# A change to a kernel

A Trainium2 kernel in raw Bass. Each change is traced through the code before it is run; then its result is given, and at the end why.

## The inputs

From the reference program:

~~~python
kernel_name = 'mk_conv_preact_d4_conv_nchw128_c5f77c'
~~~

The reference program's inputs, by name, type and shape:

~~~text
x: float32 [8, 128, 56, 56]
L0_conv_W_qkv: float32 [128, 384]
L0_conv_b_qkv: float32 [384]
L0_conv_lepe_w: float32 [128, 1, 3, 3]
L0_conv_lepe_b: float32 [128]
L0_conv_W_o: float32 [128, 128]
L0_conv_b_o: float32 [128]
L1_conv_gamma: float32 [128]
L1_conv_beta: float32 [128]
L1_conv_w_in: float32 [256, 128]
L1_conv_b_in: float32 [256]
L1_conv_w_ih: float32 [512, 256]
L1_conv_b_ih: float32 [512]
L1_conv_w_hh: float32 [512, 512]
L1_conv_b_hh: float32 [512]
L1_conv_w_out: float32 [128, 512]
L1_conv_b_out: float32 [128]
L2_conv_w3: float32 [128, 128, 3, 3]
L2_conv_w1: float32 [128, 128]
L2_conv_b: float32 [128, 128]
L3_conv_w1: float32 [128, 128, 3, 3]
L3_conv_w2: float32 [128, 128, 3, 3]
L3_conv_gamma1: float32 [128]
L3_conv_beta1: float32 [128]
L3_conv_mean1: float32 [128]
L3_conv_var1: float32 [128]
L3_conv_gamma2: float32 [128]
L3_conv_beta2: float32 [128]
L3_conv_mean2: float32 [128]
L3_conv_var2: float32 [128]
~~~

## The kernel

This version passes the check below. Parts that the changes do not touch are left out, as marked.

~~~python
import concourse.bass as bass
from concourse import mybir
from contextlib import ExitStack
F32 = mybir.dt.float32
F32R = mybir.dt.float32r
U32 = mybir.dt.uint32
ACT = mybir.ActivationFunctionType
ALU = mybir.AluOpType
AXX = mybir.AxisListType.X
B, C, H, W = 8, 128, 56, 56
HW = H * W
ROWS = 8
BLK = ROWS * W
NBLK = H // ROWS
GROUP = 4
GN_EPS = 1e-5
NWIN = 7
WIN = H // NWIN
P2 = NWIN * NWIN
W2 = WIN * WIN
HEADS = 8
HD = C // HEADS
TOPK = 4
KEYS = TOPK * W2
PAIRS = HEADS // 2
# ... lines 26 to 28 left out
SEG = 16
L = HW // SEG
WARM = 64
COLS = B * SEG
# ... lines 33 to 40 left out
IN_DVE = 12
# ... lines 42 to 53 left out
def rnn(nc, mk, a, X, bank, A, Bb, gn_tensor, gn_vector, gn_scalar, x1_dram, s_gd, s_mvw, passed):
    CH = 2 * COLS
    with ExitStack() as ctx:
        sb, _, sem = mk(ctx)
# ... lines 58 to 101 left out
        def pre_product(pe, P, q):
# ... lines 103 to 105 left out
            for i in range(NI):
                ins = split_product(pe, bank[4 + q][:, i * CH:(i + 1) * CH], [w[:, i * 128:(i + 1) * 128] for w in pin],
                                    x, True, True)
            ins.then_inc(s_pre, 1)
        def y_product(pe, Y, q):
            pe.wait_ge(s_yd, Y + 1)
            pe.wait_ge(s_sp, Y * 2 + 6)
            for k in range(NH):
                ins = split_product(pe, bank[6 + q][:, 0:CH], [w[:, k, :] for w in pout],
                                    [v[:, 2 * q:2 * q + 2, k, :] for v in hp], k == 0, k == NH - 1)
            ins.then_inc(s_y, 1)
        def tensor_pair(pe, P, q, y=None, more=True, seed=None):
# ... lines 118 to 125 left out
            for tt in range(2):
                prev = (2 * q + tt - 1) % 4
                for m in range(NH):
                    for k in range(NH):
                        if tt == 1 and m == 0:
                            pe.wait_ge(s_h, P * 8 + 4 + k + 1)
                        ins = pe.matmul(bank[m][:, tt * COLS:(tt + 1) * COLS], w_hh[:, k, m * 128:(m + 1) * 128],
                                        h[:, prev, k, :], start=False, stop=(k == NH - 1),
                                        skip_group_check=(tt == 1))
                    ins.then_inc(s_g, 1)
# ... lines 136 to 166 left out
        def normalise(dve, P, q, tok):
            dve.wait_ge(s_xa, P + 1)
            dve.tensor_tensor(xa[:], xcols(tok), A2[:].rearrange("p n s -> p (n s)").unsqueeze(1)
                              .to_broadcast([C, 2, COLS]), ALU.mult).then_inc(s_xm, 1)
            dve.wait_ge(s_xm, P * 3 + 1)
            dve.tensor_tensor(xa[:], xa[:], B2[:].rearrange("p n s -> p (n s)").unsqueeze(1)
                              .to_broadcast([C, 2, COLS]), ALU.add).then_inc(s_xm, 1)
# ... lines 174 to 178 left out
        def shrink(dve, P, q):
            dve.wait_ge(s_inp, P + 2)
            dve.wait_ge(s_tz, P * 2 + 2)
            for i in range(NI):
                dve.scalar_tensor_tensor(inp[:, i, :], bank[4 + q][:, i * CH:(i + 1) * CH], b_in[:, i:i + 1],
                                         tz[:, q, i, :], ALU.add, ALU.subtract).then_inc(s_i32, 1)
# ... lines 185 to 189 left out
        def add_y(dve, Y, q, tok):
            dve.wait_ge(s_y, Y + 1)
            dve.scalar_tensor_tensor(xcols(tok), bank[6 + q][:, 0:CH].rearrange("p (t c) -> p t c", t=2), vecs[:, 2:3],
                                     xcols(tok), ALU.add, ALU.add).then_inc(s_yd, 1)
# ... lines 194 to 279 left out
        with nc.Block() as block:
# ... lines 281 to 297 left out
            def _(pool):
                pool.sem_inc(s_g, 16)
                pool.sem_inc(s_pre, 2)
                pool.sem_inc(s_inp, 2)
                pool.sem_inc(s_xa, 1)
                pool.sem_inc(s_yd, 2)
                pool.sem_inc(s_sp, 4)
# ... lines 305 to 332 left out
            def _(dve):
# ... lines 334 to 337 left out
                def link(ins):
                    n_bn[0] += 1
                    ins.then_inc(s_bn, 1)
# ... lines 341 to 373 left out
                for k in range(NH):
                    ins = dve.tensor_tensor(d4[:, k], hs[:, 3, k, :, 0:SEG - 1], st4[:, k, :, 1:SEG], ALU.subtract)
                ins.then_inc(s_ver, 1)
                dve.wait_ge(s_ver, 1)
                dve.tensor_tensor(d, d, d, ALU.mult).then_inc(s_ver, 1)
# ... lines 379 to 413 left out
def split_product(pe, ps, w, x, first, last):
    pe.matmul(ps, w[0], x[0], start=first, stop=False)
    pe.matmul(ps, w[0], x[1], start=False, stop=False)
    return pe.matmul(ps, w[1], x[0], start=False, stop=last)
# ... lines 418 to 425 left out
def masked_conv(nc, mk, a, X, bank, A, Bb, gn_tensor, gn_vector, gn_scalar, s_gd, bn, s_bst, s_mvw,
                image_stats, xblk, passed):
    with ExitStack() as ctx:
        sb, _, sem = mk(ctx)
# ... lines 430 to 439 left out
        s_hi, s_pad, s_cv, s_ev = sem("pad_hi_ready"), sem("pad_ready"), sem("conv_product"), sem("conv_added")
        with nc.Block() as block:
# ... lines 442 to 447 left out
            def _(pool):
                pool.sem_inc(s_cv, 15)
                pool.sem_inc(s_ev, 8)
                pool.sem_inc(s_pad, 2)
# ... lines 452 to 479 left out
            def _(dve):
                gn_vector(dve, 1)
                dve.wait_ge(s_w, 80)
                dve.tensor_tensor(w3[:], w3[:], on[:].unsqueeze(1).to_broadcast([C, 9, C]), ALU.mult).then_inc(s_wr, 1)
                dve.tensor_tensor(w1[:], w1[:], off[:], ALU.mult).then_inc(s_wr, 1)
                dve.wait_ge(s_wr, 2)
                dve.tensor_tensor(w3[:, 4, :], w3[:, 4, :], w1[:], ALU.add).then_inc(s_wr, 1)
                dve.tensor_reduce(bsum[:], b2[:], AXX, ALU.add).then_inc(s_wr, 1)
# ... lines 488 to 491 left out
                with dve.Fori(0, B) as n:
                    dve.wait_ge(s_mvw, n + 2 * B)
                    for b in range(NBLK):
                        dve.wait_ge(s_cv, n * NBLK + b + 16)
                        dve.scalar_tensor_tensor(xblk(n, b), bank[b][:, 0:BLK], bsum[:], xblk(n, b), ALU.add, ALU.add)\
                            .then_inc(s_ev, 1)
                        dve.wait_ge(s_ev, n * NBLK + b + 9)
                        passed(dve)
                        ins = dve.bn_stats(bn[:, b, :], xblk(n, b))
                    ins.then_inc(s_bst, 1)
                    image_stats(dve, n, n + B)
            @block.tensor
            def _(pe):
                gn_tensor(pe, 1)
                pe.wait_ge(s_wr, 6)
                with pe.Fori(0, B // 2) as g:
                    for u in range(2):
                        n = g * 2 + u
                        for b in range(NBLK):
                            pe.wait_ge(s_pad, n * NBLK + pad_blocks(b) + 3)
                            pe.wait_ge(s_ev, n * NBLK + b + 2)
                            for k in range(9):
                                dy, dx = divmod(k, 3)
                                at = (slice(None), u, slice(b * ROWS + dy, b * ROWS + dy + ROWS), slice(dx, dx + W))
                                ins = split_product(pe, bank[b][:, 0:BLK], (w_hi[:, k, :], w_lo[:, k, :]),
                                                    (p_hi[at], p_lo[at]), k == 0, k == 8)
                            ins.then_inc(s_cv, 1)
def conv_pair(nc, mk, a, X, bank, A, Bb, gn_tensor, gn_vector, gn_scalar, xblk, passed, s_gd, out):
    with ExitStack() as ctx:
        sb, _, sem = mk(ctx)
# ... lines 522 to 540 left out
        with nc.Block() as block:
# ... lines 542 to 553 left out
            def _(pool):
                pool.sem_inc(s_c1, 8)
                pool.sem_inc(s_c2, 15)
                pool.sem_inc(s_m, 8)
                pool.sem_inc(s_r, 8)
                pool.sem_inc(s_rl, 2)
                pool.sem_inc(s_add, 2)
                pool.sem_inc(s_pz, 2)
# ... lines 562 to 584 left out
            def _(act):
# ... lines 586 to 600 left out
                def image(n, more):
                    for b in range(NBLK):
                        act.wait_ge(s_c1, n * NBLK + b + 9)
                        act.wait_ge(s_m, n * NBLK + b + (7 if b else 8))
                        act.activation(mr[:, b % 2, :], bank[b][:, 0:BLK], ACT.Relu, bias=tv[:, 0:1], scale=sv[:, 0:1])
                        act.activation(pm[0][:, 1 + b * ROWS:1 + (b + 1) * ROWS, 1:1 + W],
                                       bank[b][:, 0:BLK].rearrange("p (r c) -> p r c", c=W), ACT.Relu,
                                       bias=tv[:, 0:1], scale=sv[:, 0:1]).then_inc(s_mr, 1)
                    for b in range(NBLK):
                        act.wait_ge(s_r, n * NBLK + b + 9)
                        act.activation(res[:, b % 2, :], res[:, b % 2, :], ACT.Relu, bias=tv[:, 1:2]).then_inc(s_rl, 1)
                        if more:
                            z_block(n + 1, b)
# ... lines 614 to 617 left out
            def _(dve):
                gn_vector(dve, 2)
                dve.wait_ge(s_w, 160)
                dve.tensor_scalar(tmp[:], v4[:, :, 3], BN_EPS, None, ALU.add).then_inc(s_k, 1)
                dve.wait_ge(s_kr, 1)
                rsqrt_vector(dve, root[:], tmp[:], sv[:], s_k, 1)
                dve.tensor_tensor(sv[:], root[:], v4[:, :, 0], ALU.mult).then_inc(s_k, 1)
                dve.wait_ge(s_k, 7)
                dve.tensor_tensor(tmp[:], sv[:], v4[:, :, 2], ALU.mult).then_inc(s_k, 1)
# ... lines 627 to 629 left out
                def add_x(n, b):
                    dve.wait_ge(s_rl, n * NBLK + b + 3)
                    dve.tensor_tensor(xblk(n, b), xblk(n, b), res[:, b % 2, :], ALU.add).then_inc(s_add, 1)
# ... lines 633 to 636 left out
                with dve.Fori(0, B) as n:
                    for b in range(NBLK):
# ... lines 639 to 641 left out
                        at = (slice(None), slice(1 + b * ROWS, 1 + (b + 1) * ROWS), slice(1, 1 + W))
                        dve.scalar_tensor_tensor(rb, bank[b][:, 0:BLK].rearrange("p (r c) -> p r c", c=W), sv[:, 1:2],
                                                 pz[0][at].bitcast(F32), ALU.mult, ALU.add).then_inc(s_r1, 1)
                        dve.wait_ge(s_r1, n * NBLK + b + 1)
                        dve.tensor_tensor(rb, rb, pz[1][at].bitcast(F32), ALU.add).then_inc(s_r, 1)
# ... lines 647 to 650 left out
            def _(pe):
                gn_tensor(pe, 2)
                pe.wait_ge(s_k, 11)
                def conv(b, i, src):
                    for k in range(9):
                        dy, dx = divmod(k, 3)
                        at = (slice(None), slice(b * ROWS + dy, b * ROWS + dy + ROWS), slice(dx, dx + W))
                        ins = split_product(pe, bank[b][:, 0:BLK], (w_hi[i][:, k, :], w_lo[i][:, k, :]),
# ... lines 659 to 669 left out
def program(nc, a, out, last_stage=4):
    root = ExitStack()
    with root:
        def mk(ctx):
            def sb(n, s, d=F32):
                return ctx.enter_context(nc.sbuf_tensor(n, s, d))
            def ps(n, s, d=F32):
                return ctx.enter_context(nc.psum_tensor(n, s, d))
            def sem(n):
                return ctx.enter_context(nc.semaphore(n))
            return sb, ps, sem
        sb, psm, sem = mk(root)
# ... lines 682 to 688 left out
        bank = [psm(f"bank{i}", [128, 512]) for i in range(8)]
        t = {k: sb(k, [C, B]) for k in ("gn_gm", "gn_d", "gn_v")}
        t["group4"] = sb("group4", [C, C])
# ... lines 692 to 694 left out
        bn = sb("bn", [C, NBLK, 6])
        mv1 = sb("mv1", [C, 2])
        gm, gd, gv, group4 = t["gn_gm"], t["gn_d"], t["gn_v"], t["group4"]
# ... lines 698 to 700 left out
        s_bst = sem("block_stats")
        s_mvw = sem("image_stats")
        def passed(e):
            e.sem_inc(s_passed, 1)
        def gn_tensor(e, g):
            e.wait_ge(s_mvw, B * (g + 1))
            e.wait_ge(s_w4, 16)
            e.matmul(bank[7][:, 0:B], group4[:], mv[:, :, 0], start=True, stop=True).then_inc(s_gp, 1)
            e.wait_ge(s_gd, GN_DVE * g + 4)
            e.matmul(bank[7][:, 0:B], group4[:], gv[:], start=True, stop=True).then_inc(s_gp, 1)
        def gn_vector(e, g):
# ... lines 712 to 718 left out
            e.tensor_tensor(gv[:], gd[:], gd[:], ALU.mult).then_inc(s_gd, 1)
            e.wait_ge(s_gd, d0 + 3)
            e.tensor_tensor(gv[:], gv[:], mv[:, :, 1], ALU.add).then_inc(s_gd, 1)
            e.wait_ge(s_gp, GN_PE * g + 2)
            e.tensor_scalar(gv[:], bank[7][:, 0:B], GN_EPS, None, ALU.add).then_inc(s_gd, 1)
            e.wait_ge(s_root, g + 1)
            rsqrt_vector(e, A[:], gv[:], gd[:], s_gd, d0 + 5)
            e.scalar_tensor_tensor(Bb[:], gm[:], -1.0, A[:], ALU.mult, ALU.mult).then_inc(s_gd, 1)
# ... lines 727 to 730 left out
        def image_stats(e, n, done):
            e.wait_ge(s_bst, done + 1)
            passed(e)
            e.bn_aggr(mv1[:], bn[:].rearrange("p b s -> p (b s)")).then_inc(s_mv1, 1)
            e.wait_ge(s_mv1, done + 1)
            e.tensor_copy(mv[:, bass.ds(n, 1), :], mv1[:].unsqueeze(1)).then_inc(s_mvw, 1)
        def xblk(n, b):
            return X[:, bass.ds(PAD + n * HW + b * BLK, BLK)]
        with ExitStack() as c0:
            sb, _, sem = mk(c0)
            s_ldx = [sem("first_image_loaded"), sem("images_loaded")]
            s_ib, s_ia = sem("input_block_stats"), sem("input_aggregated")
            s_id, s_ip, s_ir = sem("input_norm_vector"), sem("input_norm_tensor"), sem("input_norm_root")
            bni, inorm = sb("bn_in", [C, NBLK, 6]), sb("input_norm", [C, 6])
            mi = inorm[:, 0:2]
            im, iv, ir, it = (inorm[:, i:i + 1] for i in range(2, 6))
# ... lines 747 to 756 left out
            s_row = sem("routes_ready")
            s_kg, s_Q, s_vg = sem("keys_gathered"), sem("queries_spread"), [sem(f"values_gathered{i}") for i in range(3)]
            s_S = sem("scores_product")
            s_mx, s_ex, s_rd = sem("score_max"), sem("exp_done"), sem("sum_reciprocal")
            s_nP, s_nF = sem("probs_normalised"), sem("first_probs_normalised")
# ... lines 762 to 767 stand in the diff
            w_o = sb("w_o", [C, C])
            lw = sb("lw", [C, 9])
            w_tap = [sb(f"w_tap_{k}", [C, 9, C], F32R) for k in ("hi", "lo")]
            vec = sb("vec", [C, 6])
            cb = sb("cb", [C, 2])
# ... lines 773 to 777 left out
            oT = sb("oT", [C, HW])
            vpad = [sb(f"vpad_{k}", [C, H + 2, W + 2], F32R) for k in ("hi", "lo")]
# ... lines 780 to 787 left out
            kg = sb("kg", [C, 2, KEYS])
            vg = sb("vg", [C, 3, 2, C])
            Pr = sb("Pr", [C, 2, PAIRS, KEYS])
            PT = sb("PT", [C, 2, PAIRS * 2 * C])
            xb = PT[:, 0, 0:2 * BLK].rearrange("p (s k) -> p s k", s=2)
            nmx = sb("nmx", [C, 2, PAIRS])
            den = sb("den", [C, 2, PAIRS])
            rden = sb("rden", [C, 2, PAIRS])
# ... lines 796 to 829 stand in the diff
            def input_scale(dve, m):
                d0 = m * IN_DVE
                dve.wait_ge(s_ir, m + 1)
                rsqrt_vector(dve, ir, iv, it, s_id, d0 + 4)
                dve.scalar_tensor_tensor(it, im, -1.0, ir, ALU.mult, ALU.mult).then_inc(s_id, 1)
                dve.tensor_copy(A[:, bass.ds(m, 1)], ir).then_inc(s_id, 1)
                dve.wait_ge(s_id, d0 + 11)
                dve.tensor_copy(Bb[:, bass.ds(m, 1)], it).then_inc(s_id, 1)
            def following(n):
                return nc.s_assert_within(n + 1, 1, B - 1, skip_runtime_bounds_check_because="n < B - 1 here")
# ... lines 840 to 842 left out
            with nc.Block() as block:
                @block.sync
                def _(sp):
                    sp.dma_start(group4[:], a["group4"]).then_inc(s_w4, 16)
                    sp.dma_start(X[:, PAD:PAD + HW], x_in[0]).then_inc(s_ldx[0], 16)
                    for dst, src in ((w_qkv[:], a["w_qkv"]), (w_o[:], a["w_o"]), (lw[:], a["lepe_w"]),
# ... lines 849 to 853 left out
                    for n in range(1, B):
                        sp.dma_start(X[:, PAD + n * HW:PAD + (n + 1) * HW], x_in[n]).then_inc(s_ldx[1], 16)
                    with sp.Fori(0, B) as n:
                        for b in range(NBLK):
                            sp.wait_ge(s_V, n * NBLK + b + 2)
                            passed(sp)
                            sp.dma_start(v_dram[bass.ds(n * P2 + b * NWIN, 6)].rearrange("(i u) k c -> (u k) i c", u=2),
                                         vst[:, b % 2, 0:3, :]).then_inc(s_vst[b % 2], 16)
                            sp.dma_start(v_dram[bass.ds(n * P2 + b * NWIN + 6, 1)].rearrange("u k c -> (u k) c"),
                                         vst[0:64, b % 2, 3, :]).then_inc(s_vst[b % 2], 16)
                        sp.wait_ge(s_tk, n * 3 + 4)
                        passed(sp)
                        sp.wait_ge(s_kg, (n * P2) + 1)
                        passed(sp)
                        sp.wait_ge(s_Tc, (n * P2) * 2 + 1)
                        passed(sp)
                        sp.dma_start(row[0:1, :], ix[:, 0:TOPK]).then_inc(s_row, 16)
                        sp.wait_ge(s_vst[0], n * (STORED * 4) + STORED * 4 + 16)
                        passed(sp)
                        sp.wait_ge(s_vst[1], n * (STORED * 3) + STORED * 3 + 16)
                        passed(sp)
                        sp.wait_ge(s_row, n * 16 + 32)
                        passed(sp)
                        sp.wait_ge(s_O, n * P2 + 3)
                        passed(sp)
                        def gather(w, slot):
                            idx = routes(sp, w)
                            sp.wait_ge(s_O, n * P2 + w + 1)
                            passed(sp)
                            for r in range(TOPK - 1):
                                fetch(sp, idx[r] + n * P2, r, slot)
                        with sp.Fori(0, P2 // 3) as k:
# ... lines 886 to 892 stand in the diff
                    sp.wait_ge(s_bak, 16 * B)
                @block.gpsimd
                def _(pool):
                    pool.memset(X[:, 0:PAD], 0.0).then_inc(s_padz, 1)
                    for k in range(2):
                        zero_border(pool, vpad[k][:].unsqueeze(1), s_padz)
# ... lines 899 to 905 stand in the diff
                    pool.sem_inc(s_vst[1], 16)
                    pool.sem_inc(s_row, 16)
                    pool.wait_ge(s_cst, 21)
                    with pool.Fori(0, B) as n:
                        pool.wait_ge(s_row, n * 16 + 32)
                        pool.wait_ge(s_q, n * NBLK + NBLK)
                        pool.wait_ge(s_k, n * NBLK + NBLK)
                        passed(pool)
                        def window(w, par):
                            pool.wait_ge(s_S, (n * P2 + w) * PAIRS)
                            passed(pool)
                            for r, i in enumerate(routes(pool, w)):
                                ins = pool.tensor_copy(kg[:, par, r * W2:(r + 1) * W2], kT[:, bass.ds(i * W2, W2)])
                            ins.then_inc(s_kg, 1)
                            pool.tensor_tensor(Qs[:, par, :].rearrange("p (h k) -> p h k", h=2),
                                               qT[:, bass.ds(w * W2, W2)].unsqueeze(1).to_broadcast([C, 2, W2]),
                                               hmask[:], ALU.mult).then_inc(s_Q, 1)
# ... lines 923 to 932 stand in the diff
                            window(k * 2 + 2, 0)
                            norm_first(k * 2, 0)
                            window(k * 2 + 3, 1)
                            norm_first(k * 2 + 1, 1)
                        window(P2 - 1, 0)
# ... lines 938 to 940 left out
                    pool.wait_ge(s_S, (B * P2 + 1) * PAIRS)
                @block.scalar
                def _(act):
                    def evac_act(act, n, b):
                        par = b % 2
                        act.wait_ge(s_pq, n * NBLK + b + 1)
                        act.wait_ge(s_Q, n * P2 + 1)
                        act.activation(qT[:, b * BLK:(b + 1) * BLK], bank[4 * par][:, 0:BLK], ACT.Identity,
                                       bias=vec[:, 5:6], scale=QSCALE).then_inc(s_q, 1)
                        act.wait_ge(s_pV, n * NBLK + b + 3)
                        act.wait_ge(s_vst[par], n * (STORED * (4 - par)) + STORED * (b // 2) + 16)
                        act.activation(vst[:, par, 0:3, :], bank[4 * par + 3][:, 0:384].rearrange("p (i c) -> p i c", c=C),
                                       ACT.Copy)
                        act.activation(vst[0:64, par, 3, :], bank[4 * par + 3][0:64, 384:512], ACT.Copy).then_inc(s_V, 1)
                    input_root(act, 0)
                    act.wait_ge(s_cst, 21)
                    with act.Fori(0, B) as n:
                        act.wait_ge(s_id, n * IN_DVE + IN_DVE)
# ... lines 959 to 968 left out
                        def exps(w, par):
                            if not isinstance(w, int):
                                act.wait_ge(s_T, n * P2 + w)
                            for j in range(PAIRS):
                                act.wait_ge(s_mx, (n * P2 + w) * PAIRS + j + 2)
                                act.activation(Pr[:, par, j, :], bank[j][:, 0:KEYS], ACT.Exp,
                                               bias=nmx[:, par, j:j + 1], accum_out=den[:, par, j:j + 1])\
                                    .then_inc(s_ex, 1)
                        def turned(w, par):
                            act.wait_ge(s_T, n * P2 + w + 2)
                            act.wait_ge(s_O, n * P2 + w + 2)
                            for i in range(2):
                                act.activation(PT[:, par, i * 512:(i + 1) * 512], bank[4 + i][:], ACT.Copy)\
                                    .then_inc(s_Tc, 1)
# ... lines 983 to 986 left out
                        passed(act)
                        act.wait_ge(s_vst[1], n * (STORED * 3) + STORED * 3 + 16)
                        passed(act)
                        act.wait_ge(s_row, n * 16 + 32)
                        passed(act)
# ... lines 992 to 994 left out
                        with act.Fori(0, (P2 - 1) // 6) as k:
                            for i in range(6):
                                exps(k * 6 + i + 1, (i + 1) % 2)
                                turned(k * 6 + i, i % 2)
                                fourth(k * 6 + i + 1, (i + 1) % 3)
                        turned(P2 - 1, 0)
                        with act.If(n < B - 1):
                            input_root(act, following(n))
# ... lines 1003 to 1009 stand in the diff
                        .then_inc(s_cst, 1)
                    for k in range(9):
                        dve.tensor_scalar(w_tap[0][:, k, :], w_o[:], lw[:, k:k + 1], None, ALU.mult).then_inc(s_cst, 1)
                        dve.wait_ge(s_cst, 2 * k + 3)
                        dve.scalar_tensor_tensor(w_tap[1][:, k, :], w_o[:], lw[:, k:k + 1],
                                                 w_tap[0][:, k, :].bitcast(F32), ALU.mult, ALU.subtract)\
                            .then_inc(s_cst, 1)
                    dve.tensor_tensor(cb[:, 0:1], vec[:, 2:3], vec[:, 3:4], ALU.add).then_inc(s_cst, 1)
                    input_mean(dve, 0)
                    input_var(dve, 0)
                    input_scale(dve, 0)
                    dve.wait_ge(s_cp, 1)
# ... lines 1022 to 1028 stand in the diff
                            dve.wait_ge(s_kg, n * P2 + 1)
                            dve.tensor_scalar(kT[:, b * BLK:(b + 1) * BLK], bank[4 * par + 1][:, 0:BLK], vec[:, 1:2],
                                              None, ALU.add).then_inc(s_k, 1)
                            dve.wait_ge(s_pv, n * NBLK + b + 1)
                            vp = [v[:, 1 + b * ROWS:1 + (b + 1) * ROWS, 1:1 + W] for v in vpad]
                            vps = bank[4 * par + 2][:, 0:BLK].rearrange("p (r c) -> p r c", c=W)
                            dve.tensor_scalar(vp[0], vps, vec[:, 2:3], None, ALU.add).then_inc(s_vh, 1)
                            dve.wait_ge(s_k, n * NBLK + b + 1)
                            dve.tensor_reduce(ks[:, b * NWIN:(b + 1) * NWIN], kT[:, b * BLK:(b + 1) * BLK]
                                              .rearrange("p (w k) -> p w k", k=W2), AXX, ALU.add).then_inc(s_qs, 1)
                            dve.wait_ge(s_vh, n * NBLK + b + 1)
                            dve.scalar_tensor_tensor(vp[1], vps, vec[:, 2:3], vp[0].bitcast(F32), ALU.add, ALU.subtract)\
                                .then_inc(s_v, 1)
                            dve.wait_ge(s_q, n * NBLK + b + 1)
                            dve.tensor_reduce(qs[:, b * NWIN:(b + 1) * NWIN], qT[:, b * BLK:(b + 1) * BLK]
                                              .rearrange("p (w k) -> p w k", k=W2), AXX, ALU.add).then_inc(s_qs, 1)
                        dve.wait_ge(s_lg, n + 1)
                        dve.tensor_scalar(lg[:], bank[0][0:P2, 0:P2], 1.0 / (W2 * W2), None, ALU.mult).then_inc(s_tk, 1)
                        dve.wait_ge(s_tk, n * 3 + 2)
                        passed(dve)
                        dve.max(m8[:], lg[:]).then_inc(s_tk, 1)
                        dve.wait_ge(s_tk, n * 3 + 3)
                        dve.wait_ge(s_row, n * 16 + 16)
                        passed(dve)
                        dve.max_index(ix[:], m8[:], lg[:]).then_inc(s_tk, 1)
                        def maxes(w, par):
                            for j in range(PAIRS):
# ... lines 1056 to 1073 stand in the diff
                                                     oh[:], ALU.mult, ALU.add).then_inc(s_o, 1)
                        def attended(w):
                            dve.wait_ge(s_O, n * P2 + w + 4)
# ... lines 1077 to 1118 stand in the diff
                    input_mean_tensor(pe, 0)
                    input_var_tensor(pe, 0)
                    pe.wait_ge(s_cst, 21)
# ... lines 1122 to 1131 stand in the diff
                            pe.wait_ge(s_xb, n * NBLK + b + 2)
                            if b >= 2:
                                pe.wait_ge(s_q, n * NBLK + b - 1)
                                pe.wait_ge(s_k, n * NBLK + b - 1)
                                pe.wait_ge(s_v, n * NBLK + b - 1)
                                pe.wait_ge(s_V, n * NBLK + b)
                            pe.matmul(bq[:, 0:BLK], w_qkv[:, 0:C], xs, start=True, stop=True).then_inc(s_pq, 1)
                            pe.matmul(bk[:, 0:BLK], w_qkv[:, C:2 * C], xs, start=True, stop=True).then_inc(s_pk, 1)
                            pe.matmul(bv[:, 0:BLK], w_qkv[:, 2 * C:3 * C],
                                      xs.rearrange("p (w r c) -> p r w c", r=ROWS, c=WIN), start=True, stop=True)\
                                .then_inc(s_pv, 1)
                            for i in range(4):
                                m = 128 if i < 3 else 64
                                ins = pe.matmul(bV[0:m, i * C:(i + 1) * C], xs[:, i * 128:i * 128 + m],
                                                w_qkv[:, 2 * C:3 * C], start=True, stop=True)
                            ins.then_inc(s_pV, 1)
                        pe.wait_ge(s_qs, (n + 1) * (2 * NBLK))
# ... lines 1149 to 1162 stand in the diff
                            pe.wait_ge(s_Q, n * P2 + w + 2)
                            for j in range(PAIRS):
                                if not (isinstance(w, int) and w == 0):
                                    pe.wait_ge(s_ex, (n * P2 + w - 1) * PAIRS + j + 2)
                                pe.matmul(bank[j][:, 0:KEYS], Qs[32 * j:32 * j + 32, par, :], kg[32 * j:32 * j + 32, par, :],
                                          start=True, stop=True).then_inc(s_S, 1)
                        def turn(w, par):
                            pe.wait_ge(s_nF, n * P2 + w + 1)
                            pe.wait_ge(s_Tc, (n * P2 + w) * 2 + 1)
                            for j in range(PAIRS):
                                if j == 2:
                                    pe.wait_ge(s_nP, n * P2 + w + 2)
                                for c in range(2):
                                    ins = pe.transpose(bank[4 + j // 2][:, (j % 2 * 2 + c) * C:(j % 2 * 2 + c + 1) * C],
                                                       Pr[:, par, j, c * C:(c + 1) * C], ident[:])
                            ins.then_inc(s_T, 1)
                        def attend(w, par, slot, third):
                            pe.wait_ge(s_Tc, (n * P2 + w) * 2 + 3)
                            pe.wait_ge(s_vg[slot], (n * (17 if slot == 0 else 16) + third) * 64 + 64)
                            pe.wait_ge(s_o, n * P2 + w + 1)
                            for j in range(PAIRS):
                                for c in range(2):
                                    ins = pe.matmul(bank[6][32 * j:32 * j + 32, 0:C],
                                                    vg[:, slot, c, 32 * j:32 * j + 32],
                                                    PT[:, par, (2 * j + c) * C:(2 * j + c + 1) * C],
                                                    start=(c == 0), stop=(c == 1))
                            ins.then_inc(s_O, 1)
# ... lines 1190 to 1227 stand in the diff
            masked_conv(nc, mk, a, X, bank, A, Bb, gn_tensor, gn_vector, gn_scalar, s_gd, bn, s_bst, s_mvw, image_stats,
                        xblk, passed)
        if last_stage > 3:
            conv_pair(nc, mk, a, X, bank, A, Bb, gn_tensor, gn_vector, gn_scalar, xblk, passed, s_gd, out)
        else:
# ... lines 1233 to 1293 left out
~~~

## The check

Each version is built for the chip and then run in the instruction-level simulator with its race detector on. The run must end, and the outputs must be finite and agree with the reference within bounds. A version can fail by a data race, a semaphore race, a deadlock, NaN or inf, wrong values, a read of memory that it has not written, or a refusal by the build. The simulator fills memory that was never written with NaN and refuses most reads of bytes that still belong to an earlier tile.

## Change 1, to the kernel above

~~~diff
--- before.py
+++ after.py
@@ -762,6 +762,7 @@
             s_T, s_Tc = sem("probs_turned"), sem("turned_copied")
             s_O, s_o, s_om = sem("attended_product"), sem("attended_ready"), sem("attended_half")
             s_out, s_ev = sem("out_product"), sem("out_added")
+            s_lp, s_la = sem("last_lepe_product"), sem("last_lepe_added")
             s_cst, s_cp = sem("consts_ready"), sem("consts_product")
             s_bak = sem("x1_saved")
             w_qkv = sb("w_qkv", [C, 3 * C])
@@ -796,34 +797,46 @@
             oh = sb("oh", [C, W2])
             NW = 10
             STORED = 32
+            OUT_LAG, ADD_LAG = 2, 3
+            STATS_AT = {13: 0, 15: 1, 20: 2, 22: 3, 27: 4, 29: 5, 30: 6}
+            MEAN_AT, VAR_AT = 32, 39
+            def lepe_steps():
+                at = {}
+                for b in range(NBLK - 1):
+                    last = (b + 1) * NWIN + OUT_LAG
+                    steps = range(3, last) if b == 0 else range(b * NWIN + ADD_LAG + 1, last)
+                    steps = [w for w in steps if w not in (MEAN_AT, VAR_AT)]
+                    for i, w in enumerate(steps):
+                        at[w] = (b, 27 * i // len(steps), 27 * (i + 1) // len(steps))
+                return at
+            LEPE_AT = lepe_steps()
             def routes(e, w):
                 return nc.values_load_multi_w_load_instructions(
                     row[0:1, bass.ds(w * TOPK, TOPK)], engines=[e.engine], min_val=0, max_val=P2 - 1,
                     skip_runtime_bounds_check_because="positions among P2 values")[1]
-            def input_stats(dve, m):
-                for b in range(NBLK):
-                    ins = dve.bn_stats(bni[:, b, :], xblk(m, b))
-                ins.then_inc(s_ib, 1)
-                dve.wait_ge(s_ib, m + 1)
+            def input_stats(dve, m, b):
+                dve.bn_stats(bni[:, b, :], xblk(m, b)).then_inc(s_ib, 1)
+            def input_aggregate(dve, m):
+                dve.wait_ge(s_ib, m * NBLK + NBLK)
                 passed(dve)
                 dve.bn_aggr(mi, bni[:].rearrange("p b s -> p (b s)")).then_inc(s_ia, 1)
             def input_mean_tensor(pe, m):
                 pe.wait_ge(s_ia, m + 1)
-                pe.matmul(bank[6][:, 0:1], group4[:], mi[:, 0:1], start=True, stop=True).then_inc(s_ip, 1)
+                pe.matmul(bank[7][:, 0:1], group4[:], mi[:, 0:1], start=True, stop=True).then_inc(s_ip, 1)
             def input_mean(dve, m):
                 d0 = m * IN_DVE
                 dve.wait_ge(s_ip, m * 2 + 1)
-                dve.tensor_copy(im, bank[6][:, 0:1]).then_inc(s_id, 1)
+                dve.tensor_copy(im, bank[7][:, 0:1]).then_inc(s_id, 1)
                 dve.wait_ge(s_id, d0 + 1)
                 dve.tensor_tensor(it, mi[:, 0:1], im, ALU.subtract).then_inc(s_id, 1)
                 dve.wait_ge(s_id, d0 + 2)
                 dve.scalar_tensor_tensor(iv, it, it, mi[:, 1:2], ALU.mult, ALU.add).then_inc(s_id, 1)
             def input_var_tensor(pe, m):
                 pe.wait_ge(s_id, m * IN_DVE + 3)
-                pe.matmul(bank[6][:, 0:1], group4[:], iv, start=True, stop=True).then_inc(s_ip, 1)
+                pe.matmul(bank[7][:, 0:1], group4[:], iv, start=True, stop=True).then_inc(s_ip, 1)
             def input_var(dve, m):
                 dve.wait_ge(s_ip, m * 2 + 2)
-                dve.tensor_scalar(iv, bank[6][:, 0:1], GN_EPS, None, ALU.add).then_inc(s_id, 1)
+                dve.tensor_scalar(iv, bank[7][:, 0:1], GN_EPS, None, ALU.add).then_inc(s_id, 1)
             def input_root(act, m):
                 act.wait_ge(s_id, m * IN_DVE + 4)
                 act.activation(ir, iv, ACT.Sqrt).then_inc(s_ir, 1)
@@ -886,7 +899,7 @@
                             for i in range(3):
                                 gather(k * 3 + i, i)
                         gather(P2 - 1, (P2 - 1) % 3)
-                        sp.wait_ge(s_ev, n * NBLK + NBLK + 4)
+                        sp.wait_ge(s_ev, n * NBLK + NBLK + 1)
                         passed(sp)
                         sp.dma_start(x1_dram[bass.ds(n, 1)].rearrange("u c k -> (u c) k"),
                                      X[:, bass.ds(PAD + n * HW, HW)]).then_inc(s_bak, 16)
@@ -899,7 +912,6 @@
                     for sm in (s_xb, s_V, s_tk, s_kg, s_S, s_O, s_T, s_ev, s_nP, s_ex, s_o, s_Tc, s_mx, s_Q):
                         pool.sem_inc(sm, 1)
                     pool.sem_inc(s_O, 2)
-                    pool.sem_inc(s_ev, 3)
                     pool.sem_inc(s_S, PAIRS - 1)
                     pool.sem_inc(s_pV, 2)
                     pool.sem_inc(s_vst[0], 16)
@@ -923,10 +935,9 @@
                         def norm_first(w, par):
                             pool.wait_ge(s_rd, (n * P2 + w) * 2 + 1)
                             passed(pool)
-                            for j in (0, 1):
-                                ins = pool.tensor_scalar(Pr[:, par, j, :], Pr[:, par, j, :],
-                                                         rden[:, par, j:j + 1], None, ALU.mult)
-                            ins.then_inc(s_nF, 1)
+                            pool.tensor_tensor(Pr[:, par, 0:2, :], Pr[:, par, 0:2, :],
+                                               rden[:, par, 0:2].unsqueeze(2).to_broadcast([C, 2, KEYS]), ALU.mult)\
+                                .then_inc(s_nF, 1)
                         window(0, 0)
                         window(1, 1)
                         with pool.Fori(0, (P2 - 3) // 2) as k:
@@ -1003,7 +1014,9 @@
                 @block.vector
                 def _(dve):
                     dve.wait_ge(s_ldx[0], 16)
-                    input_stats(dve, 0)
+                    for b in range(NBLK):
+                        input_stats(dve, 0, b)
+                    input_aggregate(dve, 0)
                     dve.wait_ge(s_w, 16 * NW)
                     dve.tensor_scalar(vec[:, 5:6], vec[:, 5:6], QSCALE, None, ALU.mult).then_inc(s_cst, 1)
                     dve.tensor_copy(hmask[:, :, 1:W2], hmask[:, :, 0:1].to_broadcast([C, 2, W2 - 1]))\
@@ -1022,7 +1035,7 @@
                     dve.tensor_tensor(cb[:, 1:2], bank[1][:, 0:1], vec[:, 4:5], ALU.add).then_inc(s_cst, 1)
                     dve.wait_ge(s_cst, 22)
                     dve.wait_ge(s_padz, 1 + 2 * BORDERS)
-                    with dve.Fori(0, B) as n:
+                    def image(n, more):
                         for b in range(NBLK):
                             par = b % 2
                             dve.wait_ge(s_pk, n * NBLK + b + 1)
@@ -1056,18 +1069,22 @@
                                 dve.wait_ge(s_S, (n * P2 + w + 1) * PAIRS + j + 1)
                                 dve.tensor_reduce(nmx[:, par, j:j + 1], bank[j][:, 0:KEYS], AXX, ALU.max, negate=True)\
                                     .then_inc(s_mx, 1)
-                        def norm(w, par, att=None):
-                            for i in range(2):
-                                dve.wait_ge(s_ex, (n * P2 + w) * PAIRS + 2 * i + 3)
-                                dve.reciprocal(rden[:, par, 2 * i:2 * i + 2], den[:, par, 2 * i:2 * i + 2])\
-                                    .then_inc(s_rd, 1)
-                                if i == 0 and att is not None:
-                                    attended(att)
-                            dve.wait_ge(s_rd, (n * P2 + w) * 2 + 2)
-                            for j in (2, 3):
-                                ins = dve.tensor_scalar(Pr[:, par, j, :], Pr[:, par, j, :],
-                                                        rden[:, par, j:j + 1], None, ALU.mult)
-                            ins.then_inc(s_nP, 1)
+                        def add_out(b):
+                            dve.wait_ge(s_out, n * NBLK + b + 1)
+                            args = (xblk(n, b), bank[7][:, 0:BLK])
+                            if b < NBLK - 1:
+                                ins = dve.scalar_tensor_tensor(*args, cb[:, 1:2], xblk(n, b), ALU.add, ALU.add)
+                            else:
+                                ins = dve.tensor_tensor(*args, xblk(n, b), ALU.add)
+                            ins.then_inc(s_ev, 1)
+                        def add_last_lepe():
+                            dve.wait_ge(s_lp, n + 1)
+                            dve.scalar_tensor_tensor(xblk(n, NBLK - 1), bank[7][:, 0:BLK], cb[:, 1:2], xblk(n, NBLK - 1),
+                                                     ALU.add, ALU.add).then_inc(s_la, 1)
+                        def out_stats(b):
+                            dve.wait_ge(s_ev, n * NBLK + b + 2)
+                            passed(dve)
+                            return dve.bn_stats(bn[:, b, :], xblk(n, b))
                         def second(w):
                             dve.wait_ge(s_om, n * P2 + w + 1)
                             dve.scalar_tensor_tensor(oT[:, bass.ds(w * W2, W2)], bank[6][:, W2:2 * W2], eo[:, 1:2],
@@ -1077,42 +1094,50 @@
                             dve.wait_ge(s_o, n * P2 + w + 1)
                             dve.tensor_scalar(oh[:], bank[6][:, 0:W2], eo[:, 0:1], None, ALU.mult).then_inc(s_om, 1)
                             second(w)
-                        maxes(0, 0)
-                        norm(0, 0)
-                        maxes(1, 1)
-                        norm(1, 1)
-                        with dve.Fori(0, (P2 - 3) // 2) as k:
-                            maxes(k * 2 + 2, 0)
-                            norm(k * 2 + 2, 0, k * 2)
-                            maxes(k * 2 + 3, 1)
-                            norm(k * 2 + 3, 1, k * 2 + 1)
-                        maxes(P2 - 1, 0)
-                        norm(P2 - 1, 0, P2 - 3)
+                        def between(w):
+                            if w >= 2:
+                                attended(w - 2)
+                            b, lag = divmod(w - NWIN, NWIN)
+                            if w == 0:
+                                add_last_lepe()
+                            if b >= 0 and lag == ADD_LAG:
+                                add_out(b)
+                            if b >= 0 and lag == ADD_LAG + 1:
+                                out_stats(b)
+                            if more and w in STATS_AT:
+                                if w == min(STATS_AT):
+                                    dve.wait_ge(s_ldx[1], 16 * (B - 1))
+                                input_stats(dve, following(n), STATS_AT[w])
+                            if more and w == max(STATS_AT) + 1:
+                                input_aggregate(dve, following(n))
+                            if more and w == MEAN_AT:
+                                input_mean(dve, following(n))
+                            if more and w == VAR_AT:
+                                input_var(dve, following(n))
+                        for w in range(P2):
+                            par = w % 2
+                            maxes(w, par)
+                            dve.wait_ge(s_ex, (n * P2 + w) * PAIRS + 3)
+                            dve.reciprocal(rden[:, par, 0:2], den[:, par, 0:2]).then_inc(s_rd, 1)
+                            between(w)
+                            dve.wait_ge(s_ex, (n * P2 + w) * PAIRS + 5)
+                            dve.reciprocal(rden[:, par, 2:4], den[:, par, 2:4]).then_inc(s_rd, 1)
+                            dve.wait_ge(s_rd, (n * P2 + w) * 2 + 2)
+                            for j in (2, 3):
+                                ins = dve.tensor_scalar(Pr[:, par, j, :], Pr[:, par, j, :],
+                                                        rden[:, par, j:j + 1], None, ALU.mult)
+                            ins.then_inc(s_nP, 1)
                         attended(P2 - 2)
                         attended(P2 - 1)
-                        more = n < B - 1
-                        with dve.If(more):
-                            dve.wait_ge(s_ldx[1], 16 * (B - 1))
-                            input_stats(dve, following(n))
-                        for b in range(NBLK):
-                            if b == 3:
-                                with dve.If(more):
-                                    input_mean(dve, following(n))
-                            if b == 4:
-                                with dve.If(more):
-                                    input_var(dve, following(n))
-                            if b == 5:
-                                with dve.If(more):
-                                    input_scale(dve, following(n))
-                            dve.wait_ge(s_out, n * NBLK + b + 1)
-                            dve.scalar_tensor_tensor(xblk(n, b), bank[b if b < NBLK - 1 else 7][:, 0:BLK], cb[:, 1:2], xblk(n, b),
-                                                     ALU.add, ALU.add).then_inc(s_ev, 1)
-                            dve.wait_ge(s_ev, n * NBLK + b + 5)
-                            passed(dve)
-                            ins = dve.bn_stats(bn[:, b, :], xblk(n, b))
-                        ins.then_inc(s_bst, 1)
+                        if more:
+                            input_scale(dve, following(n))
+                        add_out(NBLK - 1)
+                        out_stats(NBLK - 1).then_inc(s_bst, 1)
                         image_stats(dve, n, n)
                         dve.wait_ge(s_mvw, n + 1)
+                    with dve.Fori(0, B - 1) as n:
+                        image(n, True)
+                    image(B - 1, False)
                 @block.tensor
                 def _(pe):
                     pe.wait_ge(s_w4, 16)
@@ -1122,10 +1147,14 @@
                     pe.matmul(bank[1][:, 0:1], w_o[:], cb[:, 0:1], start=True, stop=True).then_inc(s_cp, 1)
                     pe.wait_ge(s_cst, 22)
                     pe.wait_ge(s_padz, 1 + 2 * BORDERS)
-                    with pe.Fori(0, B) as n:
+                    def image(n, more):
                         for b in range(NBLK):
-                            if b < 2:
-                                pe.wait_ge(s_ev, n * NBLK + (1 if b == 0 else 4))
+                            if b == 0:
+                                pe.wait_ge(s_ex, n * P2 * PAIRS + 1)
+                            if b == 1:
+                                pe.wait_ge(s_Tc, n * P2 * 2 + 1)
+                                pe.wait_ge(s_o, n * P2 + 1)
+                                pe.wait_ge(s_ev, n * NBLK + 1)
                             par = b % 2
                             xs = xb[:, par, :]
                             bq, bk, bv, bV = bank[4 * par:4 * par + 4]
@@ -1149,14 +1178,23 @@
                         pe.matmul(bank[0][0:P2, 0:P2], qs[:], ks[:], start=True, stop=True).then_inc(s_lg, 1)
                         pe.wait_ge(s_V, n * NBLK + NBLK + 1)
                         pe.wait_ge(s_v, n * NBLK + NBLK)
-                        def depthwise(b, ps, first, last):
-                            for k in range(9):
+                        def lepe(b, i0, i1, last):
+                            for i in range(i0, i1):
+                                k, part = divmod(i, 3)
                                 dy, dx = divmod(k, 3)
                                 at = (slice(None), slice(b * ROWS + dy, b * ROWS + dy + ROWS), slice(dx, dx + W))
-                                ins = split_product(pe, ps, (w_tap[0][:, k, :], w_tap[1][:, k, :]),
-                                                    (vpad[0][at], vpad[1][at]), first and k == 0, last and k == 8)
+                                ins = pe.matmul(bank[7][:, 0:BLK], w_tap[part // 2][:, k, :], vpad[part % 2][at],
+                                                start=(i == 0), stop=(last and i == 26))
                             return ins
-                        depthwise(NBLK - 1, bank[7][:, 0:BLK], True, False)
+                        def out(b):
+                            pe.wait_ge(s_o, n * P2 + (b + 1) * NWIN + 1)
+                            alone = b == NBLK - 1
+                            if alone:
+                                pe.wait_ge(s_ev, n * NBLK + b + 1)
+                            pe.matmul(bank[7][:, 0:BLK], w_o[:], oT[:, b * BLK:(b + 1) * BLK]
+                                      .rearrange("p (w r c) -> p r w c", r=ROWS, c=WIN), start=alone, stop=True)\
+                                .then_inc(s_out, 1)
+                        lepe(NBLK - 1, 0, 27, True).then_inc(s_lp, 1)
                         pe.wait_ge(s_tk, n * 3 + 2)
                         def scores(w, par):
                             pe.wait_ge(s_kg, n * P2 + w + 2)
@@ -1190,38 +1228,37 @@
                         scores(0, 0)
                         scores(1, 1)
                         turn(0, 0)
-                        def three(w, i, third):
-                            scores(w, i % 2)
-                            attend(w - 2, i % 2, i % 3, third)
-                            turn(w - 1, (i + 1) % 2)
-                        NR = (P2 - 2) // 6
-                        with pe.Fori(0, NR) as k:
-                            for i in range(6):
-                                three(k * 6 + 2 + i, i, k * 2 + i // 3)
-                        for i in range((P2 - 2) % 6):
-                            three(NR * 6 + 2 + i, i, NR * 2 + i // 3)
+                        def fill(w):
+                            if more and w - 1 in (MEAN_AT, VAR_AT):
+                                pe.wait_ge(s_id, following(n) * IN_DVE + (1 if w - 1 == MEAN_AT else 4))
+                            if w in LEPE_AT:
+                                b, i0, i1 = LEPE_AT[w]
+                                if i0 == 0 and b == 0:
+                                    pe.wait_ge(s_la, n + 1)
+                                elif i0 == 0:
+                                    pe.wait_ge(s_ev, n * NBLK + b + 1)
+                                lepe(b, i0, i1, False)
+                            b, lag = divmod(w - NWIN, NWIN)
+                            if b >= 0 and lag == OUT_LAG:
+                                out(b)
+                            if more and w in (MEAN_AT, VAR_AT):
+                                pe.wait_ge(s_ev, n * NBLK + b + 2)
+                                if w == MEAN_AT:
+                                    input_mean_tensor(pe, following(n))
+                                else:
+                                    input_var_tensor(pe, following(n))
+                        for w in range(2, P2):
+                            scores(w, w % 2)
+                            fill(w)
+                            attend(w - 2, w % 2, (w - 2) % 3, (w - 2) // 3)
+                            turn(w - 1, (w + 1) % 2)
                         attend(P2 - 2, 1, (P2 - 2) % 3, (P2 - 2) // 3)
-                        pe.wait_ge(s_ex, (n * P2 + P2 - 1) * PAIRS + 2)
-                        depthwise(0, bank[0][:, 0:BLK], True, False)
                         turn(P2 - 1, 0)
-                        pe.wait_ge(s_ex, (n * P2 + P2 - 1) * PAIRS + 3)
-                        depthwise(1, bank[1][:, 0:BLK], True, False)
                         attend(P2 - 1, 0, (P2 - 1) % 3, (P2 - 1) // 3)
-                        pe.wait_ge(s_o, n * P2 + P2 + 1)
-                        for b in range(NBLK):
-                            if b == 3:
-                                with pe.If(n < B - 1):
-                                    input_mean_tensor(pe, following(n))
-                            if b == 4:
-                                with pe.If(n < B - 1):
-                                    input_var_tensor(pe, following(n))
-                            kept = b in (0, 1, NBLK - 1)
-                            ps = bank[b if b < NBLK - 1 else 7][:, 0:BLK]
-                            ins = pe.matmul(ps, w_o[:], oT[:, b * BLK:(b + 1) * BLK]
-                                            .rearrange("p (w r c) -> p r w c", r=ROWS, c=WIN), start=not kept, stop=kept)
-                            if not kept:
-                                ins = depthwise(b, ps, False, True)
-                            ins.then_inc(s_out, 1)
+                        out(NBLK - 1)
+                    with pe.Fori(0, B - 1) as n:
+                        image(n, True)
+                    image(B - 1, False)
         if last_stage > 1:
             rnn(nc, mk, {**a, "_mv": mv}, X, bank, A, Bb, gn_tensor, gn_vector, gn_scalar, x1_dram, s_gd, s_mvw, passed)
         if last_stage > 2:
~~~

### Trace

1. Hunks in order.
 - New semaphores `s_lp`, `s_la`.
 - Constants and `LEPE_AT`. `input_stats` works per block; `input_aggregate` is new; the input mean/var products move from bank 6 to bank 7.
 - SP's x1 store waits `s_ev` at +1 instead of +4, and the pool's extra `s_ev` seed of 3 goes.
 - `norm_first` becomes one `tensor_tensor` on Pr and rden.
 - DVE: startup stats loop. `image(n, more)` unrolls the windows, with `between(w)` carrying attended, `add_out`, `out_stats` and next-image statistics. Image B-1 stands outside the Fori.
 - PE: waits for blocks 0 and 1 change. `lepe`, `out` and `fill` all use bank 7, and windows are unrolled.

2. `LEPE_AT` by hand. b=0: `range(3, 9)`, w=3..8, cuts 0,4,9,13,18,22,27. b=1: 11..15. b=2: 18..22. b=3: 25..29. b=4: `range(32, 37)` without 32, so 33..36. b=5: `range(39, 44)` without 39, so 40..43. `out(b)` falls at w=7b+9, which is 9, 16, 23, 30, 37, 44, always after that block's last slice. DVE adds at 10, 17, 24, 31, 38, 45. All 27 products are issued once per block. Index `i` gives parts (0,0), (0,1), (1,0) of w_tap and vpad, the three terms of `split_product`.

3. Is the bank 7 accumulation intact? `start=(i == 0)` opens each block over columns 0..447, and `out(b)` for b<6 has `start=False, stop=True` on the same columns. Mean at w=32 lies between out(3) at 30 and lepe(4) at 33; var at 39 lies between out(4) at 37 and lepe(5) at 40. Neither `start=True` there lands inside an open group, so the PSUM rule that the first matmul clears the whole bank's bits does no harm. Block 6 is two closed groups: `lepe(6, 0, 27, True)`, added with cb by `add_last_lepe`, then `out(6)` with start=True, added without cb. The bias is counted once per block.

4. Bank 7 against DVE reads. `s_ev` is seeded 1 by the pool list and gains 7 per image.
 - lepe(0) waits `s_la` ≥ n+1, after the last-block lepe is read.
 - lepe(b) waits 7n+b+1: seed plus b adds, so add b-1 is finished.
 - Mean at w=32 has b=3 and waits 7n+5: adds 0..3. Var has b=4 and waits 7n+6: adds 0..4.
 - `fill(33)` waits `s_id` at 12m+1, the copy of the mean. `fill(40)` waits 12m+4, the read of var.
 - out(6) waits 7n+7, adds 0..5. The next image's block 1 waits 7(n+1)+1, all seven.
 Every PE write follows the DVE read before it; no collision is left in this bank.

5. Do the new projection waits release banks 0..6? Block 0 takes 0..3: `s_ex` at `n * P2 * PAIRS + 1` is the seed plus all exps of the previous image, and each exp waited on its `s_mx`, so the max reads are included. Block 1 takes 4..7: `s_Tc` 98n+1 covers both turned copies per window, `s_o` 49n+1 covers bank 6 through `second`, and `s_ev` covers bank 7. For n=0 the seeds meet these. Startup bank 7 is read by `input_var(dve, 0)` before `input_scale`; ACT waits `s_id` 12, and PE then waits `s_xb` before the first product. Closed.

6. xb aliases PT slot 0. Could ACT write the next xb while attend(48) reads it? ACT waits `s_id` at 12n+12, which `input_scale` ends. In the new code that still follows `attended(P2 - 1)`, which waits `s_O` for the last attend. Ordered.

7. Is there a wait cycle? At b=0: out(0) in fill(9) needs `s_o` 49n+8, seven windows. attended(6) is in DVE between(8), needing attend(6), issued in PE's w=8 before fill(9). DVE reaches between(8) with scores(8) and exps(8), whose turn(6) was issued at w=7. Good. add_out(0), in between(10), needs out(0) at fill(9), already issued; lepe(1) at fill(11) needs that add. between(10) also needs attend(8), which PE issues at w=10 before fill(11). No cycle.

8. Middle trips 31 to 33. fill(32) needs add_out(3) and the aggregate, both in between(31); that needs scores(31) and attend(29), both issued by w=31. between(32) first needs attended(30); attend(30) is issued after fill(32), whose needs are met. Then `input_mean` takes the product and releases fill(33). At 39 and 40 the same holds: var_tensor waits 12m+3 from trip 32, and between(39) gives 12m+4.

9. Image tail. PE issues attend(47), turn(48), attend(48), out(6). DVE does attended(47), attended(48), then `input_scale`, which waits `s_ir`. ACT reaches `input_root` after turned(48), which needs turn(48) and attends up to 46. add_out(6) then needs out(6), whose `s_o` 49n+50 is complete. For B-1, `more` is False, and ACT's `If(n < B - 1)` also skips its root. The counts agree.

10. Statistics. `s_ib` gains 7 per image; `input_aggregate` waits 7m+7, with m=0 at startup and m=n+1 later. The blocks appear once each at 13, 15, 20, 22, 27, 29, 30, and the aggregate at 31. `s_ldx[1]` is awaited at 13. Before the next bni writes, `input_mean` waits a product that waits `s_ia`, so the old aggregate is finished. im, iv and it are rewritten at w=32 and 39, long after the `input_scale` reads for this image, ordered through PE's products.

11. Does X have a same-engine hazard? add_out(6) reads block 6 written in between(0). PE waits `s_la` before lepe(0), and DVE waits on `s_out` afterwards, so that write is complete. `out_stats(b)` waits 7n+b+2, its own add. SP stores at 7n+8, all adds. The last bn_stats increments `s_bst`, and `image_stats` waits it.

12. vpad and oT reuse: DVE rewrites vpad for the next image only after `s_out` of block 6, behind every lepe. oT block b is read after its seven seconds, and out(6) is awaited before the next image.

13. Pool: Pr `[C,2,256]` in place times rden `[C,2]` broadcast to 256, all SBUF with no PSUM operand. `s_rd` 2(49n+w)+1 covers columns 0..1; DVE writes columns 2..3 and Pr pairs 2..3. A later reciprocal waits exps behind a turn that waited `s_nF`. Legal and disjoint. `add_out` passes one PSUM tensor input.

14. Seeds as a semaphore race? The `s_ev` ≥ 1 wait at n=0 can only be met by the pool, since DVE's first add depends on PE passing it. `s_ex`, `s_Tc` and `s_o` are alike. `following(n)` under Fori(0, B-1) spans 1..7, within its bounds. The builder's handling of many register-valued waits in the unrolled body is not shown; no printed line points to a refusal.

15. Forecast: no fault was met. The riskiest new access is the mean/var product in bank 7 between lepe groups. `pe.wait_ge(s_ev, n * NBLK + b + 2)` closes it before, and the `s_id` wait in `fill` at 33 and 40 closes it after. A pass is expected, with residual doubt about the unrolled code's build.

Verdict before the run: it passes the check (chance of passing: 83 in 100).

### Result

The version passed the check. It also gave the right result on a Trainium2 chip.

## Why change 1 passed

A near version failed with a data race:

~~~text
PsumBankConflict: PSUM bank conflict (core 0): PE WRITE(bank7) and the earlier DVE READ(bank7) both use PSUM bank 7, partitions 0-31, and nothing orders them: the earlier instruction is DVE instruction #421 and engine PE is only synchronized with DVE instructions through #416.
Prior Instruction I-2897 : DVE TensorCopy wait:S[input_norm_tensor]>=R[DVE_tmp_2894] out=[dt.float32@input_norm_set+2:[[6, 128], [1, 1]]] in=[dt.float32@bank7_set:[[512, 128], [1, 1]]]  update:S[input_norm_vector]++1
[cut]
~~~

From that version to this one:

~~~diff
--- before.py
+++ after.py
@@ -1230,4 +1230,6 @@
                         turn(0, 0)
                         def fill(w):
+                            if more and w - 1 in (MEAN_AT, VAR_AT):
+                                pe.wait_ge(s_id, following(n) * IN_DVE + (1 if w - 1 == MEAN_AT else 4))
                             if w in LEPE_AT:
                                 b, i0, i1 = LEPE_AT[w]
@@ -1246,6 +1248,4 @@
                                 else:
                                     input_var_tensor(pe, following(n))
-                            if more and w - 1 in (MEAN_AT, VAR_AT):
-                                pe.wait_ge(s_id, following(n) * IN_DVE + (1 if w - 1 == MEAN_AT else 4))
                         for w in range(2, P2):
                             scores(w, w % 2)
~~~

The change puts the next image's mean and variance products into bank 7, which also holds the `lepe` accumulations. The tightest place is w = 33. At w = 32 `input_mean_tensor` writes `bank[7][:, 0:1]`, and in `between(32)` the DVE copies it with `dve.tensor_copy(im, bank[7][:, 0:1])`. `fill(33)` then opens `lepe(4, ...)` on bank 7. That block's own wait, `s_ev` at 7n + 5, only shows that `add_out(3)` in `between(31)` is finished, so it says nothing about the later copy.

`pe.wait_ge(s_id, following(n) * IN_DVE + (1 if w - 1 == MEAN_AT else 4))` covers the copy. In this version it stands at the top of `fill`, ahead of `lepe`; the value 4 does the same for `input_var` before `lepe(5, ...)` at w = 40.

The near version had the same wait at the end of `fill`, after the write. Its message names the DVE TensorCopy from bank 7 and a PE write ordered only through DVE #416, while the copy is #421. The PE instruction is not printed; from the code it is likely the first matmul of `lepe(4, ...)`. The deciding rule, that a PE write and a DVE read of one bank must be ordered, is in the message and in the Trainium skill's PSUM page.

The trace in hindsight. The forecast was right. Step 4 decided it: it gives `s_id` at 12m + 1 and 12m + 4 as the release of bank 7, and step 15 names this as the riskiest access. It does not say that `s_ev` alone falls short, or that the wait's place ahead of `lepe` matters; the near version shows that. Steps 5 and 6 lean partly on left-out ACT lines about `s_xb` and the xb writes. The pass settles step 14's doubt about the build.

To carry over. When a small product is moved into a PSUM bank that other accumulations use, check that the wait covering the DVE's read of it stands before the next matmul into that bank, and not merely somewhere in the same step.
